# Order of the Q, K and V projection pieces in the second cross-attention layer's background work

A Trainium2 kernel in Tile, reviewed for correctness before it was run.

## The reference

~~~python
import numpy as np
import jax
import jax.numpy as jnp
def _softmax(x, axis=-1):
    return jax.nn.softmax(x, axis=axis)
def _gelu(x):
    return jax.nn.gelu(x, approximate=True)
def _silu(x):
    return jax.nn.silu(x)
def _sigmoid(x):
    return jax.nn.sigmoid(x)
def _layernorm(x, axis=-1, eps=1e-05):
    m = jnp.mean(x, axis=axis, keepdims=True)
    v = jnp.var(x, axis=axis, keepdims=True)
    return (x - m) / jnp.sqrt(v + eps)
def _scatter_add(tgt, idx, src, axis=0):
    return tgt.at[idx].add(src)
def _segment_sum(src, seg, n):
    return jax.ops.segment_sum(src, seg, n)
kernel_name = 'mk_xattn_ffn_d2_seqx_r4_7c2863'
def setup_inputs(seed: int=0):
    np.random.seed(seed)
    _w = jnp.asarray
    def _rec_inputs():
        import jax
        import jax.numpy as jnp
        _rk = jax.random.key(seed)
        x = -0.0003929 + 0.9999 * jax.random.normal(jax.random.fold_in(_rk, 1), (8, 256, 256), jnp.float32)
        _lenS = 256 - jax.random.randint(jax.random.fold_in(_rk, 7), (8,), 0, max(1, 256 // 4) + 1, jnp.int32)
        _lenS2 = 256 - jax.random.randint(jax.random.fold_in(_rk, 8), (8,), 0, max(1, 256 // 4) + 1, jnp.int32)
        _ctx_768P = jax.random.normal(jax.random.fold_in(_rk, 11), (8, 16, 192), jnp.float32)
        _ctx_768c = jax.random.dirichlet(jax.random.fold_in(_rk, 511), 0.3 * jnp.ones((16,), jnp.float32), (8, 256))
        _ctx_768t = jnp.einsum('bsk,bkd->bsd', _ctx_768c, _ctx_768P)
        _ctx_768t = _ctx_768t * jax.lax.rsqrt(jnp.mean(jnp.square(_ctx_768t)) + 1e-12) * 0.953939
        ctx_768 = 0.00095986 + 0.999812 * (_ctx_768t + 0.3 * jax.random.normal(jax.random.fold_in(_rk, 611), (8, 256, 192), jnp.float32))
        _validS = jnp.arange(256)[None, :] < _lenS[:, None]
        _validS2 = jnp.arange(256)[None, :] < _lenS2[:, None]
        _causal = jnp.tril(jnp.ones((256, 256), dtype=bool))
        mask_BxS2_bf1 = jnp.ones((8, 256), dtype=bool)
        return (x, ctx_768, mask_BxS2_bf1)
    x, ctx_768, mask_BxS2_bf1 = _rec_inputs()
    def _L0_xattn_setup():
        import jax, jax.numpy as jnp
        import numpy as np
        DIM = 256
        CTX_DIM = 192
        HEADS = 16
        key = jax.random.key(seed)
        ks = jax.random.split(key, 7)
        B, N, M = (4, 1024, 64)
        x = jax.random.normal(ks[0], (B, N, DIM), dtype=jnp.float32)
        context = jax.random.normal(ks[1], (B, M, CTX_DIM), dtype=jnp.float32)
        context_mask = jnp.ones((B, M), dtype=bool)
        s_d = 1.0 / np.sqrt(DIM)
        s_c = 1.0 / np.sqrt(CTX_DIM)
        Wq = jax.random.normal(ks[2], (DIM, DIM), dtype=jnp.float32) * s_d
        Wk = jax.random.normal(ks[3], (CTX_DIM, DIM), dtype=jnp.float32) * s_c
        Wv = jax.random.normal(ks[4], (CTX_DIM, DIM), dtype=jnp.float32) * s_c
        Wo = jax.random.normal(ks[5], (DIM, DIM), dtype=jnp.float32) * s_d
        return {'x': x, 'context': context, 'context_mask': context_mask, 'Wq': Wq, 'Wk': Wk, 'Wv': Wv, 'Wo': Wo}
    _L0_xattn_all = _L0_xattn_setup()
    _L0_xattn_in = {k: v for k, v in _L0_xattn_all.items() if k in ('Wq', 'Wk', 'Wv', 'Wo')}
    del _L0_xattn_all
    def _L0_ffn_setup():
        import jax, jax.numpy as jnp
        import numpy as np
        B, SEQ, DIM = (2, 1024, 256)
        E, S = (8, 128)
        HID = 4 * DIM
        SCALE = DIM ** 0.5
        def rmsnorm(x, gamma):
            n = jnp.linalg.norm(x, axis=-1, keepdims=True)
            return x / jnp.maximum(n, 1e-12) * SCALE * gamma
        key = jax.random.key(seed)
        ks = jax.random.split(key, 4)
        w_init = lambda k, shape: jax.random.normal(k, shape, dtype=jnp.float32) * 0.02
        return {'x': jax.random.normal(ks[0], (B, SEQ, DIM), dtype=jnp.float32), 'norm_gamma': jnp.ones((DIM,), jnp.float32), 'slot_norm_gamma': jnp.ones((DIM,), jnp.float32), 'slot_embeds': jax.random.normal(ks[1], (E, S, DIM), dtype=jnp.float32), 'w1': w_init(ks[2], (E, DIM, HID)), 'b1': jnp.zeros((E, HID), jnp.float32), 'w2': w_init(ks[3], (E, HID, DIM)), 'b2': jnp.zeros((E, DIM), jnp.float32)}
    _L0_ffn_all = _L0_ffn_setup()
    _L0_ffn_in = {k: v for k, v in _L0_ffn_all.items() if k in ('norm_gamma', 'slot_norm_gamma', 'slot_embeds', 'w1', 'b1', 'w2', 'b2')}
    del _L0_ffn_all
    def _L1_xattn_setup():
        import jax, jax.numpy as jnp
        import numpy as np
        N_HEADS = 16
        D_HEAD = 64
        key = jax.random.key(seed)
        ks = jax.random.split(key, 7)
        B, SQ, SKV = (2, 512, 512)
        D_MODEL, D_COND, D_ATTN = (256, 192, N_HEADS * D_HEAD)
        return {'x': jax.random.normal(ks[0], (B, SQ, D_MODEL), jnp.float32), 'cond': jax.random.normal(ks[1], (B, SKV, D_COND), jnp.float32), 'w_q': jax.random.normal(ks[2], (D_MODEL, D_ATTN), jnp.float32) * D_MODEL ** (-0.5), 'w_k': jax.random.normal(ks[3], (D_COND, D_ATTN), jnp.float32) * D_COND ** (-0.5), 'w_v': jax.random.normal(ks[4], (D_COND, D_ATTN), jnp.float32) * D_COND ** (-0.5), 'w_out': jax.random.normal(ks[5], (D_ATTN, D_MODEL), jnp.float32) * D_ATTN ** (-0.5), 'b_out': jnp.zeros((D_MODEL,), jnp.float32)}
    _L1_xattn_all = _L1_xattn_setup()
    _L1_xattn_in = {k: v for k, v in _L1_xattn_all.items() if k in ('w_q', 'w_k', 'w_v', 'w_out', 'b_out')}
    del _L1_xattn_all
    def _L1_ffn_setup():
        import jax, jax.numpy as jnp
        import numpy as np
        DIM = 256
        def _reference_tuple_inner(x, W_r, W_k, W_v, mu_r, mu_k):
            B, T, C = x.shape
            x_prev = jnp.concatenate([jnp.zeros((B, 1, C), x.dtype), x[:, :-1, :]], axis=1)
            xr = mu_r * x + (1.0 - mu_r) * x_prev
            xk = mu_k * x + (1.0 - mu_k) * x_prev
            r = jax.nn.sigmoid(jnp.einsum('btc,dc->btd', xr, W_r))
            k = jnp.einsum('btc,dc->btd', xk, W_k)
            k_act = jnp.square(jax.nn.relu(k))
            out = r * jnp.einsum('btc,dc->btd', k_act, W_v)
            new_state = x[:, -1, :]
            return (out, new_state)
        key = jax.random.key(seed)
        ks = jax.random.split(key, 6)
        B, T, C = (8, 512, DIM)
        x = jax.random.normal(ks[0], (B, T, C), dtype=jnp.float32)
        s = 1.0 / np.sqrt(C)
        W_r = jax.random.uniform(ks[1], (C, C), jnp.float32, -s, s)
        W_k = jax.random.uniform(ks[2], (C, C), jnp.float32, -s, s)
        W_v = jax.random.uniform(ks[3], (C, C), jnp.float32, -s, s)
        mu_r = jax.random.uniform(ks[4], (C,), jnp.float32)
        mu_k = jax.random.uniform(ks[5], (C,), jnp.float32)
        return {'x': x, 'W_r': W_r, 'W_k': W_k, 'W_v': W_v, 'mu_r': mu_r, 'mu_k': mu_k}
    _L1_ffn_all = _L1_ffn_setup()
    _L1_ffn_in = {k: v for k, v in _L1_ffn_all.items() if k in ('W_r', 'W_k', 'W_v', 'mu_r', 'mu_k')}
    del _L1_ffn_all
    return {'x': x, 'ctx_768': ctx_768, 'mask_BxS2_bf1': mask_BxS2_bf1, 'L0_xattn_Wq': _L0_xattn_in['Wq'], 'L0_xattn_Wk': _L0_xattn_in['Wk'], 'L0_xattn_Wv': _L0_xattn_in['Wv'], 'L0_xattn_Wo': _L0_xattn_in['Wo'], 'L0_ffn_norm_gamma': _L0_ffn_in['norm_gamma'], 'L0_ffn_slot_norm_gamma': _L0_ffn_in['slot_norm_gamma'], 'L0_ffn_slot_embeds': _L0_ffn_in['slot_embeds'], 'L0_ffn_w1': _L0_ffn_in['w1'], 'L0_ffn_b1': _L0_ffn_in['b1'], 'L0_ffn_w2': _L0_ffn_in['w2'], 'L0_ffn_b2': _L0_ffn_in['b2'], 'L1_xattn_w_q': _L1_xattn_in['w_q'], 'L1_xattn_w_k': _L1_xattn_in['w_k'], 'L1_xattn_w_v': _L1_xattn_in['w_v'], 'L1_xattn_w_out': _L1_xattn_in['w_out'], 'L1_xattn_b_out': _L1_xattn_in['b_out'], 'L1_ffn_W_r': _L1_ffn_in['W_r'], 'L1_ffn_W_k': _L1_ffn_in['W_k'], 'L1_ffn_W_v': _L1_ffn_in['W_v'], 'L1_ffn_mu_r': _L1_ffn_in['mu_r'], 'L1_ffn_mu_k': _L1_ffn_in['mu_k']}
def reference(x, ctx_768, mask_BxS2_bf1, L0_xattn_Wq, L0_xattn_Wk, L0_xattn_Wv, L0_xattn_Wo, L0_ffn_norm_gamma, L0_ffn_slot_norm_gamma, L0_ffn_slot_embeds, L0_ffn_w1, L0_ffn_b1, L0_ffn_w2, L0_ffn_b2, L1_xattn_w_q, L1_xattn_w_k, L1_xattn_w_v, L1_xattn_w_out, L1_xattn_b_out, L1_ffn_W_r, L1_ffn_W_k, L1_ffn_W_v, L1_ffn_mu_r, L1_ffn_mu_k):
    import jax
    import jax.numpy as jnp
    def _L0_xattn_ref(x, context, context_mask, Wq, Wk, Wv, Wo):
        import jax, jax.numpy as jnp
        import numpy as np
        DIM = 256
        CTX_DIM = 192
        HEADS = 16
        B, N, _ = x.shape
        M = context.shape[1]
        hd = DIM // HEADS
        scale = hd ** (-0.5)
        q = (x @ Wq).reshape(B, N, HEADS, hd).transpose(0, 2, 1, 3)
        k = (context @ Wk).reshape(B, M, HEADS, hd).transpose(0, 2, 1, 3)
        v = (context @ Wv).reshape(B, M, HEADS, hd).transpose(0, 2, 1, 3)
        scores = jnp.einsum('bhid,bhjd->bhij', q, k) * scale
        max_neg = -jnp.finfo(scores.dtype).max
        scores = jnp.where(context_mask[:, None, None, :], scores, max_neg)
        attn = jax.nn.softmax(scores, axis=-1)
        out = jnp.einsum('bhij,bhjd->bhid', attn, v)
        out = out.transpose(0, 2, 1, 3).reshape(B, N, DIM)
        return out @ Wo
    def _L0_ffn_ref(x, norm_gamma, slot_norm_gamma, slot_embeds, w1, b1, w2, b2):
        import jax, jax.numpy as jnp
        import numpy as np
        B, SEQ, DIM = (2, 1024, 256)
        E, S = (8, 128)
        HID = 4 * DIM
        SCALE = DIM ** 0.5
        def rmsnorm(x, gamma):
            n = jnp.linalg.norm(x, axis=-1, keepdims=True)
            return x / jnp.maximum(n, 1e-12) * SCALE * gamma
        xn = rmsnorm(x, norm_gamma)
        sn = rmsnorm(slot_embeds, slot_norm_gamma)
        logits = jnp.einsum('bnd,esd->bnes', xn, sn)
        dispatch = jax.nn.softmax(logits, axis=1)
        b, n, e, s = logits.shape
        combine = jax.nn.softmax(logits.reshape(b, n, e * s), axis=-1)
        slots = jnp.einsum('bnd,bnes->besd', xn, dispatch)
        h = jnp.einsum('besd,edh->besh', slots, w1) + b1[None, :, None, :]
        h = jax.nn.gelu(h, approximate=False)
        eo = jnp.einsum('besh,ehd->besd', h, w2) + b2[None, :, None, :]
        eo = eo.reshape(b, e * s, DIM)
        out = jnp.einsum('bmd,bnm->bnd', eo, combine)
        return out
    def _L1_xattn_ref(x, cond, w_q, w_k, w_v, w_out, b_out):
        import jax, jax.numpy as jnp
        import numpy as np
        N_HEADS = 16
        D_HEAD = 64
        B, SQ, _ = x.shape
        SKV = cond.shape[1]
        scale = D_HEAD ** (-0.5)
        q = (x @ w_q).reshape(B, SQ, N_HEADS, D_HEAD)
        k = (cond @ w_k).reshape(B, SKV, N_HEADS, D_HEAD)
        v = (cond @ w_v).reshape(B, SKV, N_HEADS, D_HEAD)
        attn = jnp.einsum('bqhd,bkhd->bhqk', q, k) * scale
        attn = jax.nn.softmax(attn, axis=-1)
        out = jnp.einsum('bhqk,bkhd->bqhd', attn, v).reshape(B, SQ, N_HEADS * D_HEAD)
        return out @ w_out + b_out
    def _L1_ffn_ref(x, W_r, W_k, W_v, mu_r, mu_k):
        import jax, jax.numpy as jnp
        import numpy as np
        DIM = 256
        def _reference_tuple_inner(x, W_r, W_k, W_v, mu_r, mu_k):
            B, T, C = x.shape
            x_prev = jnp.concatenate([jnp.zeros((B, 1, C), x.dtype), x[:, :-1, :]], axis=1)
            xr = mu_r * x + (1.0 - mu_r) * x_prev
            xk = mu_k * x + (1.0 - mu_k) * x_prev
            r = jax.nn.sigmoid(jnp.einsum('btc,dc->btd', xr, W_r))
            k = jnp.einsum('btc,dc->btd', xk, W_k)
            k_act = jnp.square(jax.nn.relu(k))
            out = r * jnp.einsum('btc,dc->btd', k_act, W_v)
            new_state = x[:, -1, :]
            return (out, new_state)
        return _reference_tuple_inner(x, W_r, W_k, W_v, mu_r, mu_k)[0]
    x = x + _L0_xattn_ref(_layernorm(x, axis=-1), ctx_768, mask_BxS2_bf1, L0_xattn_Wq, L0_xattn_Wk, L0_xattn_Wv, L0_xattn_Wo)
    x = x + _L0_ffn_ref(_layernorm(x, axis=-1), L0_ffn_norm_gamma, L0_ffn_slot_norm_gamma, L0_ffn_slot_embeds, L0_ffn_w1, L0_ffn_b1, L0_ffn_w2, L0_ffn_b2)
    x = x + _L1_xattn_ref(_layernorm(x, axis=-1), ctx_768, L1_xattn_w_q, L1_xattn_w_k, L1_xattn_w_v, L1_xattn_w_out, L1_xattn_b_out)
    x = x + _L1_ffn_ref(_layernorm(x, axis=-1), L1_ffn_W_r, L1_ffn_W_k, L1_ffn_W_v, L1_ffn_mu_r, L1_ffn_mu_k)
    return x
_drawn_inputs = setup_inputs
def setup_inputs(seed=0):
    import zlib
    import numpy as np
    out = dict(_drawn_inputs(seed))
    spreads = {'L0_ffn_norm_gamma': (1.0, 0.2),
     'L0_ffn_slot_norm_gamma': (1.0, 0.2),
     'L0_ffn_b1': (0.0, 0.277),
     'L0_ffn_b2': (0.0, 0.1),
     'L1_xattn_b_out': (0.0, 0.1)}
    factors = {'L1_ffn_W_r': 3.291, 'L1_ffn_mu_r': 8.0}
    for name, (base, spread) in spreads.items():
        noise = np.random.default_rng([zlib.crc32(name.encode()), seed]).standard_normal(out[name].shape)
        drawn = base * np.exp(spread * noise) if base else spread * noise
        out[name] = jnp.asarray(drawn.astype(out[name].dtype))
    for name, factor in factors.items():
        out[name] = (out[name] * factor).astype(out[name].dtype)
    return out
~~~

## The kernel before

This version passed the check below.

Parts that the change does not touch are left out, as marked.

~~~python
from contextlib import ExitStack
import concourse.bass as bass
import concourse.tile as tile
from concourse import mybir
from concourse.masks import make_identity
from concourse._compat import with_exitstack
F32 = mybir.dt.float32
U8 = mybir.dt.uint8
AF = mybir.ActivationFunctionType
ALU = mybir.AluOpType
AX = mybir.AxisListType
P = 128
B, S, D, C = 8, 256, 256, 192
NT = B * S // P
H = 16
HD0, HD1 = 16, 64
DA = H * HD1
E, SL, HID = 8, 128, 1024
BIG = float(2.0**100)
EPS = 1e-5
def run_grouped(steps, background, pieces, order, size=2):
    background = list(background)
    groups = [steps[i : i + size] for i in range(0, len(steps), size)]
    depth = max(len(s) for s in steps)
    for n in range(len(groups) + depth - 1):
        for k in order:
            if k is None:
                for piece in background[:pieces]:
                    piece()
                background = background[pieces:]
            elif 0 <= n - k < len(groups):
                for step in groups[n - k]:
# ... lines 33 to 50 left out
def kernel_body(ctx: ExitStack, tc: tile.TileContext, a: dict, out: bass.AP):
    nc = tc.nc
    const = ctx.enter_context(tc.tile_pool(name="const", bufs=1))
    stat = ctx.enter_context(tc.tile_pool(name="stat", bufs=2))
    work = ctx.enter_context(tc.tile_pool(name="work", bufs=2))
    ps = ctx.enter_context(tc.tile_pool(name="ps", bufs=1, space=bass.MemoryType.PSUM))
# ... lines 57 to 62 left out
    def ps_big(name):
        return ps.tile([P, 1024], F32, tag="big", bufs=2, name=name)
    def ps_mm(name):
        return ps.tile([P, 512], F32, tag="mm", bufs=3, name=name)
    def ps_o(name):
        return ps.tile([P, 512], F32, tag="o", bufs=1, name=name)
    x_sb = const.tile([P, NT, D], F32, name="x_sb")
    ctx0T = const.tile([P, B * S], F32, name="ctx0T")
    ctx1T = const.tile([P, B * S], F32, name="ctx1T")
    ident = const.tile([P, P], F32, name="ident")
    gam = const.tile([P, 2], F32, name="gam")
    sgam = const.tile([P, 2], F32, name="sgam")
    b1 = const.tile([P, E, HID // P], F32, name="b1")
    anyk = const.tile([P, B], F32, name="anyk")
    epsb = const.tile([P, 1], F32, name="epsb")
# ... lines 78 to 84 left out
    def ln_half(half, name):
        mv = stat.tile([P, 8, 2], F32, tag="mv", name=f"mv_{name}")
        for i in range(8):
            st = stat.tile([P, 6], F32, tag="bst", bufs=4, name=f"bst_{name}_{i}")
            nc.vector.bn_stats(st, x_sb[:, half * 8 + i, :])
            nc.vector.bn_aggr(mv[:, i, :], st)
        rstd = stat.tile([P, 8], F32, tag="rstd", name=f"rstd_{name}")
# ... lines 92 to 94 left out
    def ln_pair(p, name):
        mv = stat.tile([P, 4, 2], F32, tag="mvp", bufs=4, name=f"mvp_{name}")
        for i in range(4):
            st = stat.tile([P, 6], F32, tag="bst", bufs=4, name=f"bst_{name}_{i}")
            nc.vector.bn_stats(st, x_sb[:, 4 * p + i, :])
            nc.vector.bn_aggr(mv[:, i, :], st)
        rstd = stat.tile([P, 4], F32, tag="rstdp", bufs=4, name=f"rstdp_{name}")
# ... lines 102 to 104 left out
    def normed(b, mv, scl, name, of=8):
        xh = work.tile([P, 2, D], F32, tag="xh", bufs=3, name=f"xh_{name}_{b}")
# ... lines 107 to 127 left out
    snT = moe_pool.enter_context(tc.tile_pool(name="snp", bufs=1)).tile(
        [P, 2, E * SL], F32, name="snT"
    )
    with ExitStack() as l0:
        w0 = l0.enter_context(tc.tile_pool(name="w0", bufs=1))
        p0 = l0.enter_context(tc.tile_pool(name="p0", bufs=2))
# ... lines 134 to 137 left out
        wk = w0.tile([P, 2, 512], F32, name="wk")
# ... lines 139 to 142 left out
        maskb = w0.tile([P, B * S], U8, name="maskb")
        nc.scalar.dma_start(maskb, a["mask"].partition_broadcast(P))
        wq = w0.tile([P, 2, 512], F32, name="wq")
        nc.scalar.dma_start(wq, a["wq0"].rearrange("(c p) f -> p c f", p=P))
        cq = w0.tile([P, 1], F32, name="cq")
        nc.scalar.dma_start(cq, a["cq"])
        wv = w0.tile([P, 2, D], F32, name="wv")
# ... lines 150 to 156 left out
        wo = w0.tile([P, 2, D], F32, name="wo")
        nc.sync.dma_start(wo, a["wo0"].rearrange("(c p) f -> p c f", p=P))
        se = w0.tile([P, E, D], F32, name="se")
# ... lines 160 to 169 left out
        ssq = stat.tile([P, E], F32, tag="ssq", bufs=1, name="ssq")
        def slot_sum(e):
            sq = work.tile([P, 2, D], F32, tag="xh", bufs=3, name=f"sq_{e}")
# ... lines 173 to 179 left out
        def slot_piece(e2):
            sn = work.tile([P, 2, D], F32, tag="xh", bufs=3, name=f"sn_{e2}")
# ... lines 182 to 195 left out
        Vs = [w0.tile([P, 4, H // 2, 3, HD0], F32, name=f"V0_{i}") for i in range(2)]
        for v in Vs:
            nc.gpsimd.memset(v[:, :, :, 1, :], 0.0)
        def proj0(p):
            QT = p0.tile([P, 4, 512], F32, tag="QT", name=f"QT0_{p}")
            KT = p0.tile([P, 4, 512], F32, tag="KT", name=f"KT0_{p}")
            V = Vs[p % 2]
            xT = p0.tile([P, 2, 512], F32, tag="xT", name=f"xT0_{p}")
            tok = slice(512 * p, 512 * (p + 1))
            def xt_piece(bl):
# ... lines 206 to 208 left out
                nc.vector.tensor_copy(xT[:, :, bl * S : (bl + 1) * S], pt)
            def q_piece(t):
                pq = ps_mm(f"q0_{p}_{t}")
                for c in range(2):
# ... lines 213 to 243 left out
            def v_piece(u):
# ... lines 245 to 254 left out
                for w in range(2):
# ... lines 256 to 260 left out
                    )
            pieces = [lambda bl=bl: xt_piece(bl) for bl in range(2)]
            pieces += [lambda t=t: q_piece(t) for t in range(4)]
            pieces += [lambda t=t: k_piece(t) for t in range(4)]
            pieces += [lambda u=u: v_piece(u) for u in range(2)]
            return (QT, KT, V), pieces
        def steps0(p, QT, KT, V):
            steps = []
            for bl in range(2):
                b = 2 * p + bl
                blk = {}
                for n in range(8):
# ... lines 273 to 276 left out
                    def scores(n=n, t=t, u=u, heads=heads, tag=tag, st=st, blk=blk, b=b, bl=bl):
                        if n == 0:
                            blk["Z"] = stat.tile([P, 2, H], F32, tag="Z0", bufs=2, name=f"Z_{tag}")
# ... lines 280 to 292 left out
                        nm = stat.tile([P, 2, 2], F32, tag="nm0", bufs=4, name=f"nm_{tag}")
                        nc.vector.tensor_reduce(nm, sc, AX.X, ALU.max, negate=True)
                        ex = p0.tile([P, 2, 2, S], F32, tag="ex", bufs=4, name=f"ex_{tag}")
# ... lines 296 to 305 left out
                    def transposes(tag=tag, st=st):
                        et = p0.tile([P, 2, 2, S], F32, tag="et", bufs=4, name=f"et_{tag}")
# ... lines 308 to 331 left out
                    def weights(tag=tag, blk=blk):
                        rz = stat.tile([P, 2, H], F32, tag="rz0", bufs=2, name=f"rz_{tag}")
                        nc.vector.reciprocal(rz, blk["Z"])
                        rb = p0.tile([P, 2, D], F32, tag="rb", bufs=1, name=f"rb_{tag}")
# ... lines 336 to 345 left out
                        zb = p0.tile([P, 2, S], F32, tag="zb", bufs=1, name=f"zb_{tag}")
                        nc.scalar.copy(zb, pz)
                        blk["zb"] = zb
                    def scale(tag=tag, blk=blk):
                        ot = p0.tile([P, 2, S], F32, tag="ot", bufs=2, name=f"ot_{tag}")
# ... lines 351 to 382 left out
        stats0 = [ln_pair(0, "l0_0")]
        ops, pieces = proj0(0)
        for piece in pieces[6:10] + pieces[10:] + pieces[:6]:
            piece()
        stats0 += [ln_pair(p, f"l0_{p}") for p in range(1, 4)]
        steps, background = [], []
        for p in range(4):
            steps += steps0(p, *ops)
            if p < 3:
                ops, pieces = proj0(p + 1)
                background += pieces + [None] * (16 - len(pieces))
            else:
                background += [lambda e2=e2: slot_piece(e2) for e2 in range(4)]
        for e in range(E):
            background[12 + 16 * (e // 4) + e % 4] = lambda e=e: slot_sum(e)
        def half0():
            moe_stats[0] = ln_pair(0, "moe_0")
            slot_scale()
        background = [f or (lambda: None) for f in background]
        background.insert(45, half0)
        run_grouped(steps, background, 2, (0, 3, None, 1, 2))
    xat_stats = {}
    with ExitStack() as l0f:
        pm = l0f.enter_context(tc.tile_pool(name="pm", bufs=2))
        def routing(g):
            CT = pm.tile([P, 2, E, S], F32, tag="CT", bufs=2, name=f"CT_{g}")
            rzn = stat.tile([P, 4], F32, tag="rzn", bufs=2, name=f"rzn_{g}")
            slots = [
                pm.tile([P, 2, 2, SL], F32, tag="se", bufs=18, name=f"slots_{g}_{e}")
# ... lines 412 to 414 left out
            scl = stat.tile([P, 4], F32, tag="scl", bufs=2, name=f"scl_{g}")
# ... lines 416 to 423 left out
            for bl in range(2):
                b = 2 * g + bl
                st = {}
                def prepare(b=b, st=st):
                    st["xh"] = normed(b, mv, scl, "moe", of=4)
                    pt = transposed(st["xh"], f"xm_{b}")
                    xnT = pm.tile([P, 2, S], F32, tag="xnT", name=f"xnT_{b}")
# ... lines 431 to 435 left out
                def by_token(t, b=b, bl=bl, st=st):
# ... lines 437 to 446 left out
                    nm = stat.tile([P, 4], F32, tag="nm", bufs=4, name=f"nmn_{b}_{t}")
                    nc.vector.tensor_reduce(nm[:, 0:1], pl, AX.X, ALU.max, negate=True)
                    en = pm.tile([P, 1024], F32, tag="em", bufs=4, name=f"en_{b}_{t}")
                    z = stat.tile([P, 4], F32, tag="zm", bufs=4, name=f"zn_{b}_{t}")
# ... lines 451 to 455 left out
                    for m in range(2):
                        lg = pm.tile([P, 512], F32, tag="lg", bufs=6, name=f"lg_{b}_{t}_{m}")
# ... lines 458 to 473 left out
                def by_slot(q, b=b, st=st):
# ... lines 475 to 482 left out
                    nm = stat.tile([P, 4], F32, tag="nm", bufs=4, name=f"nms_{b}_{q}")
                    nc.vector.tensor_reduce(nm, pl, AX.X, ALU.max, negate=True)
                    es = pm.tile([P, 1024], F32, tag="em", bufs=4, name=f"es_{b}_{q}")
                    es = es.rearrange("p (i n) -> p i n", i=4)
                    z = stat.tile([P, 4], F32, tag="zm", bufs=4, name=f"zs_{b}_{q}")
# ... lines 488 to 500 left out
                def turn_slot(q, b=b, st=st):
                    dt = pm.tile([P, 2, 512], F32, tag="dt", bufs=2, name=f"dt_{b}_{q}")
# ... lines 503 to 532 left out
                for t in range(2):
                    steps.append([lambda f=by_token, t=t: f(t), lambda f=turn_token, t=t: f(t)])
                for q in range(2):
                    steps.append(
                        [
                            lambda f=by_slot, q=q: f(q),
                            lambda f=turn_slot, q=q: f(q),
                            lambda f=fill, q=q: f(q),
                        ]
                    )
            pieces = [scales]
            depth = max(len(s) for s in steps)
            for n in range(len(steps) + depth - 1):
                for k in range(depth):
                    if 0 <= n - k < len(steps) and k < len(steps[n - k]):
                        pieces.append(steps[n - k][k])
            return pieces, slots, CT, rzn
        late = []
        def experts(g, slots):
            eos, cur = [], {}
            def up(e, hc):
                if hc == 0:
                    w1 = pm.tile([P, 2, HID], F32, tag="w1", name=f"w1_{g}_{e}")
                    nc.sync.dma_start(w1, a["w1"][e].rearrange("(c p) f -> p c f", p=P))
                    w2 = pm.tile([P, HID // P, D], F32, tag="w2", name=f"w2_{g}_{e}")
                    nc.sync.dma_start(w2, a["w2"][e].rearrange("(c p) f -> p c f", p=P))
                    b2 = pm.tile([P, D], F32, tag="b2", name=f"b2_{g}_{e}")
                    nc.sync.dma_start(b2, a["b2"][e].partition_broadcast(P))
                    cur[e] = dict(w1=w1, w2=w2, b2=b2, ht=[])
                c_ = cur[e]
                if hc % 2 == 0:
                    c_["ph"] = ps_mm(f"ph_{g}_{e}_{hc}").rearrange("p (i n) -> p i n", i=2)
                ph = c_["ph"][:, hc % 2, :]
                for c in range(2):
                    nc.tensor.matmul(
                        ph,
                        lhsT=c_["w1"][:, c, hc * P : (hc + 1) * P],
                        rhs=slots[e][:, c, :, :].rearrange("p b s -> p (b s)"),
                        start=(c == 0),
                        stop=(c == 1),
                    )
                ht = pm.tile([P, 256], F32, tag="ht", bufs=14, name=f"ht_{g}_{e}_{hc}")
                nc.scalar.activation(ht, ph, AF.Gelu, bias=b1[:, e, hc : hc + 1])
                c_["ht"].append(ht)
            def down(e, k):
                c_, b = cur[e], k // 4
                if k == 0:
                    c_["pe"] = ps_o(f"pe_{g}_{e}").rearrange("p (b d) -> p b d", b=2)
                for hc in range(2 * (k % 4), 2 * (k % 4) + 2):
                    nc.tensor.matmul(
                        c_["pe"][:, b, :],
                        lhsT=c_["ht"][hc][:, b * SL : (b + 1) * SL],
                        rhs=c_["w2"][:, hc, :],
                        start=(hc == 0),
                        stop=(hc == HID // P - 1),
                    )
                if k == 7:
                    eo = pm.tile([P, 2, D], F32, tag="se", bufs=18, name=f"eo_{g}_{e}")
                    nc.vector.tensor_tensor(
                        eo, c_["pe"], c_["b2"].unsqueeze(1).to_broadcast([P, 2, D]), ALU.add
                    )
                    eos.append(eo)
            def piece(e, hc):
                up(e, hc)
                if late:
                    late.pop(0)()
                if hc == HID // P - 1:
                    late.extend(lambda k=k: down(e, k) for k in range(8))
            return [lambda e=e, hc=hc: piece(e, hc) for e in range(E) for hc in range(8)], eos
        def combine(g, bl, t, eos, CT, rzn):
            pc = ps_mm(f"pc_{g}_{bl}_{t}")
            for e in range(E):
                nc.tensor.matmul(
                    pc[:, :D],
                    lhsT=CT[:, bl, e, t * P : (t + 1) * P],
                    rhs=eos[e][:, bl, :],
                    start=(e == 0),
                    stop=(e == E - 1),
                )
            n = 2 * (2 * g + bl) + t
            nc.vector.scalar_tensor_tensor(
                x_sb[:, n, :],
                pc[:, :D],
                rzn[:, 2 * bl + t : 2 * bl + t + 1],
                x_sb[:, n, :],
                ALU.mult,
                ALU.add,
            )
        def finish(g, eos, CT, rzn):
            pieces = [
                lambda bl=bl, t=t: combine(g, bl, t, eos, CT, rzn)
                for bl in range(2)
                for t in range(2)
            ]
            def stats():
                xat_stats[g] = ln_pair(g, f"xat_{g}")
            return pieces + [stats]
        pieces, slots, CT, rzn = routing(0)
        for piece in pieces:
            piece()
        ending = []
        for g in range(4):
            work_, eos = experts(g, slots)
            here = (eos, CT, rzn)
            side = list(ending)
            if g < 3:
                moe_stats[g + 1] = ln_pair(g + 1, f"moe_{g + 1}")
                pieces, slots, CT, rzn = routing(g + 1)
                side += pieces
            for n, piece in enumerate(work_):
                piece()
                if n % 2 == 1 and n > 8 and side:
                    side.pop(0)()
            for piece in side:
                piece()
            ending = finish(g, *here)
        for piece in late + ending:
            piece()
    moe_pool.close()
    ffn_stats = {}
    with ExitStack() as l1:
        w1p = l1.enter_context(tc.tile_pool(name="w1p", bufs=1))
        p1 = l1.enter_context(tc.tile_pool(name="p1", bufs=2))
        wq = w1p.tile([P, 2, DA], F32, name="wq1")
        nc.sync.dma_start(wq, a["wq1"].rearrange("(c p) f -> p c f", p=P))
        wk = w1p.tile([P, 2, DA], F32, name="wk1")
        nc.sync.dma_start(wk[:, 0, :], a["wk1"][0:P, :])
        nc.sync.dma_start(wk[0:64, 1, :], a["wk1"][P:C, :])
        wv = w1p.tile([P, 2, DA], F32, name="wv1")
        nc.sync.dma_start(wv[:, 0, :], a["wv1"][0:P, :])
        nc.sync.dma_start(wv[0:64, 1, :], a["wv1"][P:C, :])
        wo = w1p.tile([P, DA // P, D], F32, name="wo1")
        nc.gpsimd.memset(wk[64:65, 1, :], 0.0)
        nc.gpsimd.memset(wv[64:65, 1, :], 0.0)
        nc.sync.dma_start(wo, a["wo1"].rearrange("(c p) f -> p c f", p=P))
        bo = w1p.tile([P, D], F32, name="bo1")
        nc.sync.dma_start(bo, a["bo1"].partition_broadcast(P))
        def proj1(b):
            QT = p1.tile([P, 8, S], F32, tag="QT", bufs=2, name=f"QT1_{b}")
            KT = p1.tile([P, 8, S], F32, tag="KT", bufs=2, name=f"KT1_{b}")
            V = p1.tile([P, 2, DA], F32, tag="V", bufs=2, name=f"V1_{b}")
            xT = p1.tile([P, 2, S], F32, tag="xT", bufs=1, name=f"xT1_{b}")
            tok = slice(S * b, S * (b + 1))
            def xt_piece():
                mv, rstd = xat_stats[b // 2]
                pt = transposed(normed(b, mv, rstd, "l1", of=4), f"x1_{b}", transpose)
                nc.vector.tensor_copy(xT, pt)
                for t in range(2):
                    nc.gpsimd.tensor_tensor(
                        x_sb[:, 2 * b + t, :], x_sb[:, 2 * b + t, :], bo, ALU.add
                    )
            def q_piece(t2):
                pq = ps_mm(f"q1_{b}_{t2}").rearrange("p (t n) -> p t n", t=2)
                for i in range(2):
                    t = 2 * t2 + i
                    for c in range(2):
                        matmul(
                            pq[:, i, :],
                            lhsT=wq[:, c, t * P : (t + 1) * P],
                            rhs=xT[:, c, :],
                            start=(c == 0),
                            stop=(c == 1),
                        )
                nc.vector.tensor_scalar(
                    QT[:, 2 * t2 : 2 * t2 + 2, :], pq, HD1**-0.5, None, ALU.mult
                )
            def k_piece(t2):
                pk = ps_mm(f"k1_{b}_{t2}").rearrange("p (t n) -> p t n", t=2)
                for i in range(2):
                    t = 2 * t2 + i
                    matmul(
                        pk[:, i, :],
                        lhsT=wk[:, 0, t * P : (t + 1) * P],
                        rhs=ctx0T[:, tok],
                        start=True,
                        stop=False,
                    )
                    matmul(
                        pk[:, i, :],
                        lhsT=wk[0:65, 1, t * P : (t + 1) * P],
                        rhs=ctx1T[0:65, tok],
                        start=False,
                        stop=True,
                    )
                nc.scalar.copy(KT[:, 2 * t2 : 2 * t2 + 2, :], pk)
            def v_piece(u, m):
                pv = ps_mm(f"v1_{b}_{u}_{m}")
                t0 = S * b + u * P
                cols = slice(m * 512, (m + 1) * 512)
                matmul(
                    pv, lhsT=ctx0T[:, t0 : t0 + P], rhs=wv[:, 0, cols], start=True, stop=False
                )
                matmul(
                    pv, lhsT=ctx1T[0:65, t0 : t0 + P], rhs=wv[0:65, 1, cols], start=False, stop=True
                )
                if m == 0:
                    nc.scalar.copy(V[:, u, cols], pv)
                else:
                    nc.vector.tensor_copy(V[:, u, cols], pv)
            pieces = [xt_piece]
            pieces += [lambda t=t: q_piece(t) for t in range(4)]
            pieces += [lambda t=t: k_piece(t) for t in range(4)]
            pieces += [lambda u=u, m=m: v_piece(u, m) for u in range(2) for m in range(2)]
            return (QT, KT, V), pieces
        def steps1(b, QT, KT, V):
            steps = []
            blk = {}
            for t in range(8):
                tag = f"1_{b}_{t}"
                st = {}
                def scores(t=t, tag=tag, st=st):
                    sc = ps_big(f"sc_{tag}").rearrange("p (h q k) -> p h q k", h=2, q=2)
                    for qb in range(2):
                        for i in range(2):
                            r = slice(64 * i, 64 * i + 64)
                            matmul(
                                sc[:, i, qb, :],
                                lhsT=QT[r, t, qb * P : (qb + 1) * P],
                                rhs=KT[r, t, :],
                                start=True,
                                stop=True,
                            )
                    nm = stat.tile([P, 2, 2], F32, tag="nm1", bufs=4, name=f"nm_{tag}")
                    nc.vector.tensor_reduce(nm, sc, AX.X, ALU.max, negate=True)
                    ex = p1.tile([P, 2, 2, S], F32, tag="ex", bufs=4, name=f"ex_{tag}")
                    z = stat.tile([P, 2, 2], F32, tag="z1", bufs=4, name=f"z_{tag}")
                    for qb in range(2):
                        for i in range(2):
                            nc.scalar.activation(
                                ex[:, i, qb, :],
                                sc[:, i, qb, :],
                                AF.Exp,
                                bias=nm[:, i, qb : qb + 1],
                                accum_out=z[:, i, qb : qb + 1],
                            )
                    st["ex"], st["z"] = ex, z
                def norm(tag=tag, st=st):
                    rz = stat.tile([P, 2, 2], F32, tag="rz1", bufs=4, name=f"rz_{tag}")
                    nc.vector.reciprocal(rz, st["z"])
                    ex = st["ex"].rearrange("p h q k -> p (h q) k")
                    nc.gpsimd.tensor_tensor(
                        ex,
                        ex,
                        rz.rearrange("p h q -> p (h q)").unsqueeze(2).to_broadcast([P, 4, S]),
                        ALU.mult,
                    )
                def transposes(tag=tag, st=st):
                    et = p1.tile([P, 2, 2, S], F32, tag="et", bufs=4, name=f"et_{tag}")
                    for i in range(2):
                        pt = ps_mm(f"pe_{tag}_{i}").rearrange("p (c q) -> p c q", c=2)
                        for qb in range(2):
                            for c in range(2):
                                transpose(
                                    pt[:, c, qb * P : (qb + 1) * P],
                                    st["ex"][:, i, qb, c * P : (c + 1) * P])
                        nc.vector.tensor_copy(et[:, i, :, :], pt)
                    st["et"] = et
                def values(t=t, tag=tag, st=st):
                    if t == 0:
                        blk["ot"] = p1.tile([P, 8, S], F32, tag="ot", bufs=2, name=f"ot_{tag}")
                    if t % 2 == 0:
                        blk["o"] = ps_o(f"o_{tag}").rearrange("p (t q) -> p t q", t=2)
                    for c in range(2):
                        for i in range(2):
                            h = 2 * t + i
                            matmul(
                                blk["o"][64 * i : 64 * i + 64, t % 2, :],
                                lhsT=V[:, c, h * HD1 : (h + 1) * HD1],
                                rhs=st["et"][:, i, c, :],
                                start=(c == 0),
                                stop=(c == 1),
                            )
                    if t % 2 == 1:
                        nc.scalar.copy(blk["ot"][:, t - 1 : t + 1, :], blk["o"])
                def project(tag=tag):
                    po = ps_mm(f"po_{tag}").rearrange("p (q d) -> p q d", q=2)
                    for qb in range(2):
                        for c in range(8):
                            matmul(
                                po[:, qb, :],
                                lhsT=blk["ot"][:, c, qb * P : (qb + 1) * P],
                                rhs=wo[:, c, :],
                                start=(c == 0),
                                stop=(c == 7),
                            )
                    nc.vector.tensor_tensor(
                        x_sb[:, 2 * b : 2 * b + 2, :], po, x_sb[:, 2 * b : 2 * b + 2, :], ALU.add
                    )
                def normed_scores(scores=scores, norm=norm):
                    scores()
                    norm()
                steps.append(
                    [normed_scores, transposes, values] + ([project] if t == 7 else [])
                )
            return steps
        ops, pieces = proj1(0)
        for piece in pieces:
            piece()
        steps, background = [], []
        for b in range(B):
            steps += steps1(b, *ops)
            if b < B - 1:
                ops, pieces = proj1(b + 1)
                background += pieces + [None] * (16 - len(pieces))
        def half1():
            ffn_stats[0] = ln_half(0, "ffn_0")
        background = [f or (lambda: None) for f in background]
        background.insert(80, half1)
        run_grouped(steps, background, 4, (0, 3, None, 1, 2))
    with ExitStack() as l1f:
        wf = l1f.enter_context(tc.tile_pool(name="wf", bufs=1))
        pf_ = l1f.enter_context(tc.tile_pool(name="pf", bufs=2))
        wts = {}
        for n in ("wrT", "wkT", "wvT"):
            wts[n] = wf.tile([P, 2, D], F32, name=f"sb_{n}")
            nc.sync.dma_start(wts[n], a[n].rearrange("(c p) f -> p c f", p=P))
        mu = wf.tile([P, 4], F32, name="mu")
        nc.sync.dma_start(mu[:, 0:2], a["mu_r"])
        nc.sync.dma_start(mu[:, 2:4], a["mu_k"])
        omu = wf.tile([P, 4], F32, name="omu")
        nc.vector.tensor_scalar(omu, mu, -1.0, 1.0, ALU.mult, ALU.add)
        ffn_stats[1] = ln_half(1, "ffn_1")
        steps = []
        for b in range(B):
            st = {}
            def mix(b=b, st=st):
                mv, rstd = ffn_stats[b // 4]
                pt = transposed(normed(b, mv, rstd, "ffn"), f"xf_{b}")
                yT = pf_.tile([P, 2, S + 1], F32, tag="yT", name=f"yT_{b}")
                nc.gpsimd.memset(yT[:, :, 0:1], 0.0)
                nc.vector.tensor_copy(yT[:, :, 1 : S + 1], pt)
                for k, n in enumerate(("r", "k")):
                    m = pf_.tile([P, 2, S], F32, tag=f"x{n}", name=f"x{n}_{b}")
                    for c in range(2):
                        i = 2 * k + c
                        nc.scalar.activation(
                            m[:, c, :], yT[:, c, 1 : S + 1], AF.Copy, scale=mu[:, i : i + 1]
                        )
                        nc.vector.scalar_tensor_tensor(
                            m[:, c, :],
                            yT[:, c, 0:S],
                            omu[:, i : i + 1],
                            m[:, c, :],
                            ALU.mult,
                            ALU.add,
                        )
                    st[n] = m
            def keys(b=b, st=st):
                pk = ps_mm(f"pk_{b}")
                for d in range(2):
                    for c in range(2):
                        nc.tensor.matmul(
                            pk[:, d * S : (d + 1) * S],
                            lhsT=wts["wkT"][:, c, d * P : (d + 1) * P],
                            rhs=st["k"][:, c, :],
                            start=(c == 0),
                            stop=(c == 1),
                        )
                ka = pf_.tile([P, 512], F32, tag="ka", name=f"ka_{b}")
                nc.scalar.activation(ka, pk, AF.Relu)
                nc.gpsimd.tensor_tensor(ka, ka, ka, ALU.mult)
                st["ka"] = ka.rearrange("p (d n) -> p d n", d=2)
                pr = ps_mm(f"pr_{b}")
                for t in range(2):
                    for c in range(2):
                        nc.tensor.matmul(
                            pr[:, t * D : (t + 1) * D],
                            lhsT=st["r"][:, c, t * P : (t + 1) * P],
                            rhs=wts["wrT"][:, c, :],
                            start=(c == 0),
                            stop=(c == 1),
                        )
                r = pf_.tile([P, 512], F32, tag="rs", name=f"rs_{b}")
                nc.scalar.activation(r, pr, AF.Sigmoid)
                st["rs"] = r
            def values(b=b, st=st):
                pv = ps_mm(f"pv_{b}")
                for t in range(2):
                    for d in range(2):
                        nc.tensor.matmul(
                            pv[:, t * D : (t + 1) * D],
                            lhsT=st["ka"][:, d, t * P : (t + 1) * P],
                            rhs=wts["wvT"][:, d, :],
                            start=(d == 0),
                            stop=(d == 1),
                        )
                y = pf_.tile([P, 2, D], F32, tag="y", name=f"y_{b}")
                yf = y.rearrange("p t d -> p (t d)")
                nc.vector.tensor_tensor(yf, pv, st["rs"], ALU.mult)
                nc.gpsimd.tensor_tensor(
                    yf, yf, x_sb[:, 2 * b : 2 * b + 2, :].rearrange("p t d -> p (t d)"), ALU.add
                )
                nc.sync.dma_start(
                    out[S * b : S * (b + 1), :].rearrange("(t p) d -> p t d", p=P), y
                )
            steps.append([mix, keys, values])
        run_pipeline(steps)
def _layout(i):
    import numpy as np
    f = lambda k: np.asarray(i[k])
    cols = lambda v: np.ascontiguousarray(v.reshape(2, P).T)
    wq0 = np.zeros((D, H, 32), np.float32)
    wq0[:, :, :HD0] = f("L0_xattn_Wq").reshape(D, H, HD0)
    wk0 = np.zeros((C + 1, H, 32), np.float32)
# ... lines 937 to 967 left out
def kernel(**inputs):
# ... lines 969 to 973 left out
    for name, v in _layout(inputs).items():
        arrays[f"in_{name}_dram"] = v
        aps[name] = nc.dram_tensor(
            f"in_{name}_dram", v.shape, mybir.dt.from_np(v.dtype), kind="ExternalInput"
        ).ap()
    out = nc.dram_tensor("out_0_dram", (B * S, D), F32, kind="ExternalOutput").ap()
# ... lines 980 to 984 left out
~~~

## The change

The second cross-attention layer prepares batch b+1's Q, K and V in small background pieces while batch b's attention steps run. The new order puts the K and V pieces, which depend only on the context, directly after the piece that normalises and transposes x. The Q pieces go last, so the transposed x has time to arrive before the tensor engine needs it. The arithmetic, tiles and pools stay the same.

~~~diff
--- before.py
+++ after.py
@@ -729,11 +729,11 @@
                     nc.scalar.copy(V[:, u, cols], pv)
                 else:
                     nc.vector.tensor_copy(V[:, u, cols], pv)
             pieces = [xt_piece]
-            pieces += [lambda t=t: q_piece(t) for t in range(4)]
             pieces += [lambda t=t: k_piece(t) for t in range(4)]
             pieces += [lambda u=u, m=m: v_piece(u, m) for u in range(2) for m in range(2)]
+            pieces += [lambda t=t: q_piece(t) for t in range(4)]
             return (QT, KT, V), pieces
         def steps1(b, QT, KT, V):
             steps = []
             blk = {}
~~~

## The check

The check is the build for the chip, then a run in the instruction-level simulator with its race detector on. The run must end, and the outputs must be finite and agree with the reference within bounds. The ways it can end:

A. it passes
B. a data race: two accesses to the same memory (SBUF, PSUM or DRAM) that nothing orders, a PSUM bank conflict among them
C. a semaphore race: a wait that different increments can meet, or an increment or clear that is not ordered with a wait and can change what the wait sees
D. deadlock or hang: instructions wait on each other for ever, whether the build finds the cycle, the simulator stops, or the run times out
E. NaN or inf turns up in an output or on the way
F. wrong values: finite, but they differ from the reference by more than the check allows
G. a read of memory that was never written or still holds another tile's data, or an access out of bounds
H. the build refuses the kernel: no space, an operand or instruction that the hardware rules do not allow, or a check of the builder such as low-precision accumulation
I. the chip stops the program with an error

## The review, before the run

**Schedule.** `proj1` still yields 1 + 4 + 4 + 4 = 13 pieces, padded to 16. `run_grouped(steps, background, 4, (0, 3, None, 1, 2))` takes four pieces per n, with two steps per group and four groups per batch. For batch b, the pieces of `proj1(b+1)` now fall as follows:
- n=4b: xt, k0, k1, k2.
- n=4b+1: k3, v0, v1, v2.
- n=4b+2: v3, q0, q1, q2.
- n=4b+3: q3.

**Are Q, K and V written before they are read?** `scores` of batch b+1 starts at n=4b+4, after q3. `background.insert(80, half1)` shifts `proj1(6)` and `proj1(7)` by one. Their last Q pieces have indices 93 and 109, so n=23 and n=27, while their scores start at n=24 and n=28. No read precedes its write.

**xT, `bufs=1`.** It now lives until q3 at n=4b+3. The next `xT` is first written at n=4b+4, later in code order. This is safe.

**QT and KT, `bufs=2`.** The tiles of b+1 take the slots of b-1, whose last reader is `scores` of group 4b-1 at n=4b-1. KT(b+1) is first written at n=4b and QT(b+1) at n=4b+2. Both are safe.

**V, `bufs=2`: the place that deserves the least trust.** V(b+1) needs the slot of V(b-1). The last readers of V(b-1) are the `values` calls of group 4b-1 (t=6,7), which run at n=4b+1 in position 2. Previously V(b+1) was first written at n=4b+2. Now v0's `nc.scalar.copy(V[:, u, cols], pv)` is in the `None` position of n=4b+1, before those reads in code order. From b=1 on, each V therefore waits for work written after it. With the shift the same holds at n=21 and n=25.

This becomes a deadlock only if `values` of group 4b-1 depends in turn on the blocked copies:
- v0, v1 and v2 can fill all three `mm` buffers while V(b+1) has no slot.
- The next `mm` users in code order are k=1, `transposes` of group 4b, and they stall too.
- `values` of group 4b-1 takes no `mm` buffer. It writes `ps_o`, which the previous `nc.scalar.copy(blk["ot"]...)` releases.
- Its `et` tiles come from `transposes` of group 4b-1 at n=4b, whose `mm` tiles precede v0.
- Those `et` slots (`bufs=4`) come from group 4b-3, consumed at n=4b-1.
- `ot` was taken at t=1.

The slot edge is the only backward edge, and no path leads from the V copy back to those matmuls. The scheduler can issue ready `values` matmuls past blocked copies and transposes. V(b-1) is then released and the three `mm` buffers drain. The cost is a stall. If an unseen `matmul` or `transpose` helper forced tensor-engine order, the stall would become a cycle; nothing shown does.

**Races.** A slot handover waits for every accessor of the old tile, the later `values` reads included, so V(b-1) is not overwritten early. All semaphores are generated; none is written by hand.

**x_sb.** `xt_piece` stays first, so the order of normalise, adding `bo` and `project` is unchanged. `half1` at n=20 still follows batch 3's `project` at n=18.

**PSUM.** Two-bank `big` ×2, `mm` ×3 and `o` ×1 make eight banks, as before. Each K, V or Q group opens and closes in sequence on its own tile. In `values`, the two interleaved groups occupy partitions 0–63 and 64–127. The Trainium skill's "PSUM — Partial Sum Buffer" confines a start's clearing to the quadrants written, so the halves do not disturb each other.

**Uninitialised reads.** The K and V pieces read `wk[0:65, 1, ...]` and `wv[0:65, 1, ...]`. Rows 0–63 come from DMA and row 64 from memset, both issued before `proj1(0)`. Tile tracks those writes, so using them sooner only waits.

**Numerics, shapes, space.** Operands, accumulation order and tile sizes are identical. No new instruction form appears.

Chances: A 0.80, B 0.02, C 0.01, D 0.12, E 0.01, F 0.01, G 0.02, H 0.01, I 0.00.

Forecast: A.

## The result

The version deadlocked.

~~~text
DeadlockException: Deadlock detected!
Tile xh_l1_6_8094 (needed by I-8095, InstTensorScalarPtr from kernel.py::109) is waiting for a slot of tag 'xh' of pool 'work' (bufs=3); all of that tag's slots are held by xh_l1_3_6968, xh_l1_4_7334, xh_l1_5_7700.
Tile V1_2_6246 (needed by I-6708, InstTensorCopy from kernel.py::729) is waiting for a slot of tag 'V' of pool 'p1' (bufs=2); all of that tag's slots are held by V1_0_6163, V1_1_6242.
Tile pe_1_1_0_0_6718 (needed by I-6719, InstMatmult from kernel.py::60) is waiting for a slot of tag 'mm' of pool 'ps' (bufs=3); all of that tag's slots are held by v1_2_0_0_6705, v1_2_0_1_6709, v1_2_1_0_6713.
If the tiles on a line above must be live at the same time, raise bufs= for their tag or give some of them another tag.
  line 980, in kernel: with _tile.TileContext(nc) as tc:
~~~

## The repair

A later version passed the same check. Against the failing version:

~~~diff
--- before.py
+++ after.py
@@ -725,20 +725,20 @@
                 matmul(
                     pv, lhsT=ctx1T[0:65, t0 : t0 + P], rhs=wv[0:65, 1, cols], start=False, stop=True
                 )
                 if m == 0:
                     nc.scalar.copy(V[:, u, cols], pv)
                 else:
                     nc.vector.tensor_copy(V[:, u, cols], pv)
             pieces = [xt_piece]
             pieces += [lambda t=t: k_piece(t) for t in range(4)]
+            pieces += [lambda t=t: q_piece(t) for t in range(4)]
             pieces += [lambda u=u, m=m: v_piece(u, m) for u in range(2) for m in range(2)]
-            pieces += [lambda t=t: q_piece(t) for t in range(4)]
             return (QT, KT, V), pieces
         def steps1(b, QT, KT, V):
             steps = []
             blk = {}
             for t in range(8):
                 tag = f"1_{b}_{t}"
                 st = {}
                 def scores(t=t, tag=tag, st=st):
                     sc = ps_big(f"sc_{tag}").rearrange("p (h q k) -> p h q k", h=2, q=2)
~~~

## Why

**The order that causes it.** `run_grouped(steps, background, 4, (0, 3, None, 1, 2))` emits, at each n, scores, project, four background pieces, transposes, then values. Each group holds two steps, so batch 0 is groups 0–3 and batch 1 starts at group 4.

The pieces of `proj1(2)` are background entries 16–28. In the failing version they run xt, k0–k3, four V pieces, q0–q3. At n=5 entries 20–23 are emitted: k3 and the first three V pieces. In code order, n=5 then contains:

1. Three V pieces. Each takes one `mm` tile and copies it into `V1_2`.
2. k=1: `transposes` of group 4 (batch 1, t=0 and 1). Its first tile is `pe_1_1_0_0`.
3. k=2: `values` of group 3 (batch 0, t=6 and 7). These are the last readers of `V1_0`.

**How the message comes about.** Tag `V` has two buffers, held by `V1_0` and `V1_1`. The first write of `V1_2` (I-6708, the copy at line 729) needs the slot of `V1_0`, whose last readers come later in code order. This is the only backward wait among the three in the message.

Until that copy runs, `v1_2_0_0`, `v1_2_0_1` and `v1_2_1_0` keep all three `mm` slots. `pe_1_1_0_0` comes after them in code order and waits for one of them. The cycle closes if `values` of group 3 stays behind I-6719, the tensor instruction that first writes `pe_1_1_0_0`. Then `V1_0` is never released.

The `xh` line fits as a consequence. `xh_l1_3`, `xh_l1_4` and `xh_l1_5` belong to entries 32, 48 and 64, so n=8, 12 and 16. Their normalisation ran ahead, and they hold their slots because the work that reads them is stuck. `xh_l1_6` comes after them in code order.

`V1_1` met no such wait because the second slot was free. `V1_2` is the first V that needs a used slot.

**What the evidence does not settle.** It does not show what kept the `values` matmuls behind I-6719. Their `et` inputs appear to be ready: the `mm` tiles used to make them precede the V tiles in the tag's order, and the V tiles already hold all three slots. No wait on tag `o` is listed. Other work did run ahead, as the `xh` holders show.

What most likely remains is an order among tensor-engine instructions. It may come from the `matmul` and `transpose` helpers (I-6719 is traced to line 60, which is left out above) or from the scheduler itself. No run separates the two.

**The repair.** It moves the q pieces ahead of the V pieces: xt, k0–k3, q0–q3, V. At n=5 the background is now k3, q0, q1, q2. The first V copy of `proj1(2)` falls at n=6, after the `values` of group 3 at n=5.

In general V(b+1) is first written at n=4b+2, and V(b-1) is last read at n=4b+1. The one-entry shift from `background.insert(80, half1)` does not change this: the V pieces of batches 6 and 7 start at entries 90 and 106, so n=22 and n=26.

The q pieces at n=5 also take `mm` slots, but they copy into `QT`. `QT1_2` takes the slot of `QT1_0`, whose last scores ran at n=3.

The backward wait is gone, so this is a cure. The repaired version passed the check. It keeps the K pieces ahead of Q, so that half of the reordering was harmless.

Raising `bufs` of tag `V` to 3 would also remove the slot wait; not run, and its SBUF room is not shown.

## On a chip

The build stops, so no program reaches a chip. If this order of waits did reach one, the engines would wait for each other for ever: the Trainium skill's "TensorE: Matmul & The Clock Gate" says matmuls stay in program order and only weight loads are pulled ahead, so a `values` matmul queued behind the blocked transpose could not overtake it. That the emitted order would be the code order is inferred, not shown.

## The review in hindsight

The review named the cause and chose another letter. It found that v0's copy comes "before those reads in code order", counted that v0, v1 and v2 fill all three `mm` buffers, and saw that the transposes of group 4b stall next. D got 0.12.

The step that went wrong is "The scheduler can issue ready `values` matmuls past blocked copies and transposes." For the transposes, that assumes reordering on the engine that `values` and `transposes` share. The review even stated the condition that would break it: "If an unseen `matmul` or `transpose` helper forced tensor-engine order, the stall would become a cycle; nothing shown does."

The printed code gave reason to leave that point open. This layer calls `matmul` and `transpose`, while the experts and the last FFN call `nc.tensor.matmul`. The tuple `(0, 3, None, 1, 2)` places k=1 before k=2 on the tensor engine. With a backward slot wait and every `mm` slot held, the review rested on an overtake that no line guaranteed. The bodies of the helpers are left out, so their content is not its miss.

## What to carry to other kernels

When pieces of a software pipeline are reordered, compute for each tag the trip of the new tile's first write and the trip of the last read of the tile whose slot it needs, including the position inside the trip. If the write comes first in code order, count the PSUM slots its producers hold while they wait. If those fill a tag that a tensor instruction ahead of the last read also needs, and tensor-engine order is forced between the two, treat it as a deadlock. Where that order is forced, do not rely on the scheduler to move that read ahead on the same engine.
